# A change to a kernel

A Trainium2 kernel in raw Bass. Each change is traced through the code before it is run; then its result is given, and at the end why.

## The inputs

The reference program's inputs, by name, type and shape:

~~~text
x: float32 [3125, 256]
src: int32 [50000]
dst: int32 [50000]
edge_type_8: int32 [50000]
edge_weight: float32 [50000]
L0_gnn_weight: float32 [8, 8192]
L0_ffn_gamma: float32 [256]
L0_ffn_beta: float32 [256]
L0_ffn_Wr: float32 [256, 8]
L0_ffn_br: float32 [8]
L0_ffn_W1: float32 [8, 256, 512]
L0_ffn_b1: float32 [8, 512]
L0_ffn_W2: float32 [8, 512, 256]
L0_ffn_b2: float32 [8, 256]
~~~

## The kernel

This version passes the check below. Parts that the changes do not touch are left out, as marked.

~~~python
from contextlib import ExitStack
import numpy as np
import concourse.bass as bass
from concourse import mybir
F32 = mybir.dt.float32
F32R = mybir.dt.float32r
I32 = mybir.dt.int32
U32 = mybir.dt.uint32
ALU = mybir.AluOpType
ACT = mybir.ActivationFunctionType
AX = mybir.AxisListType
P = 128
N, D = 3125, 256
E = 50000
R = 8
NB = 8
SB = D // NB
X, H = 8, 512
DC, HC = D // P, H // P
EPS = 1e-5
TN = 125
NT = N // TN
GT = 3
NG = NT // GT
PAD = GT - 1
SLOT = P
COLS = GT * SLOT
FULL = N // P
REST = N - FULL * P
YB = 4
HALVES = 2 * X
STAGES = 6
EC = (E + P - 1) // P
EB = (EC + P - 1) // P
QC = 4
SHORTEST = 2
LEAST = (4, 3, 3)
ECP = EC + QC * max(LEAST)
RING = 4
LAG = 2
THIRD = 21846
NEVER = 4096
FAR = 1.0e4
ORDER = [24, 22, 23, 21, 0, 20, 19, 1, 18, 17, 2, 16, 15, 3, 14, 13, 4, 12, 11, 5, 10, 9, 6, 8, 7]
PIECES = (4, 3, 3)
PARTS = {(0, "up"): (0, 0), (0, "down"): (0, 1), (1, "up"): (0, 2), (1, "down"): (0, 3),
         (2, "up"): (1, 0), (2, "down"): (1, 1), (3, "up"): (1, 2),
         (3, "down"): (2, 0), (4, "up"): (2, 1), (4, "down"): (2, 2)}
assert all(a <= b for a, b in zip(PIECES, LEAST)) and ECP <= EB * P and len(PARTS) % 2 == 0
assert NT * TN == N and NG * GT + 1 == NT and sorted(ORDER) == list(range(NT))
def build_program(nc, x, src, dst, rel, norm, gnn_w, gamma, beta, wr, br, w1, b1, w2, b2,
                  starts_f, starts_i, least, out):
    y = nc.dram_tensor("y_rows", [N * R, D], F32).ap()
    y_nodes = y.rearrange("(n r) d -> n (r d)", r=R)
    top = ExitStack()
    with top:
        def sb(stack, name, shape, dt=F32):
            return stack.enter_context(nc.sbuf_tensor(name, shape, dt))
        def sem(name):
            return top.enter_context(nc.semaphore(name))
        bank = [top.enter_context(nc.psum_tensor(f"bank{i}", [P, 512], F32)) for i in range(8)]
        row_t = sb(top, "row_t", [P, ECP], I32)
        dst_t = sb(top, "dst_t", [P, ECP])
        norm_t = sb(top, "norm_t", [P, ECP])
        ident = sb(top, "ident", [P, P])
        iota = sb(top, "iota", [P, TN])
        starts = sb(top, "starts", [P, NT])
# ... lines 68 to 70 left out
        turns_s = sb(top, "turns_s", [1, 2], I32)
        gam = sb(top, "gam", [P, DC])
        bet = sb(top, "bet", [P, DC])
        wr_s = sb(top, "wr_s", [P, DC, X])
        br_s = sb(top, "br_s", [P, X])
        b1_s = sb(top, "b1_s", [P, X, HC])
        b2_s = sb(top, "b2_s", [X, D])
        iota8 = sb(top, "iota8", [P, X])
        zero_r = sb(top, "zero_r", [P, TN + 1], F32R)
        mv = sb(top, "mv", [P, FULL + 1, 2])
        rs = sb(top, "rs", [P, FULL + 1])
        rt = sb(top, "rt", [P, FULL + 1])
        ve = sb(top, "ve", [P, FULL + 1])
        with ExitStack() as staging:
            w_stage = sb(staging, "w_stage", [P, STAGES, DC * H])
        hh = sb(top, "hh", [P, 2, HC, COLS], F32R)
        with ExitStack() as staging:
            hidden = sb(staging, "hidden", [P, 2, HC, COLS])
        hl = sb(top, "hl", [P, 2, HC, COLS], F32R)
        with ExitStack() as early:
            xall = sb(early, "xall", [P, FULL + 1, D])
            stat_x = sb(early, "stat_x", [P, FULL + 1, 6])
            xnorm = sb(early, "xnorm", [P, 2, D])
            wbh = sb(early, "wbh", [P, DC, R, P], F32R)
            wbl = sb(early, "wbl", [P, DC, R, P], F32R)
            xph = sb(early, "xph", [P, 2, DC, P], F32R)
            xpl = sb(early, "xpl", [P, 2, DC, P], F32R)
            ybuf = sb(early, "ybuf", [P, YB, R, DC, P])
            wraw = sb(early, "wraw", [P, DC, R, P])
            e_src = sb(early, "e_src", [P, EB, P], I32)
            e_dst = sb(early, "e_dst", [P, EB, P], I32)
            e_rel = sb(early, "e_rel", [P, EB, P], I32)
            e_norm = sb(early, "e_norm", [P, EB, P])
            rowf = sb(early, "rowf", [P, EB, P])
            dstf = sb(early, "dstf", [P, EB, P])
            diag = sb(early, "diag", [P, 2 * EB, P])
            iota_t = sb(early, "iota_t", [NT, EC])
            hit = sb(early, "hit", [NT, EC])
            hit2 = sb(early, "hit2", [NT, EC])
            ones = sb(early, "ones", [P, NT])
            mnmx = sb(early, "mnmx", [P, 2, EB])
            ends = sb(early, "ends", [NT, 2])
            least_s = sb(early, "least_s", [NT, 1])
            lohi = sb(early, "lohi", [NT, 4])
            lohi_i = sb(early, "lohi_i", [NT, 2], I32)
        w1h = sb(top, "w1h", [P, DC, X, H], F32R)
        w1l = sb(top, "w1l", [P, DC, X, H], F32R)
        w2h = sb(top, "w2h", [P, HC, X, D], F32R)
        w2l = sb(top, "w2l", [P, HC, X, D], F32R)
        gath = sb(top, "gath", [P, QC * RING, D])
        idx = sb(top, "idx", [P, QC * RING], I32)
        m_s = sb(top, "m_s", [P, 2 * QC, TN])
        iota_s = sb(top, "iota_s", [P, TN])
        xtf = sb(top, "xtf", [P, DC, COLS])
        xth = sb(top, "xth", [P, 2, DC, COLS], F32R)
        xtl = sb(top, "xtl", [P, 2, DC, COLS], F32R)
        xz = sb(top, "xz", [P, GT, D])
        x1 = sb(top, "x1", [P, 2, GT, D])
        stat = sb(top, "stat", [P, GT, 6])
        logit = sb(top, "logit", [P, GT, X])
        mx8 = sb(top, "mx8", [P, GT, X])
        ix8 = sb(top, "ix8", [P, GT, X], U32)
        ixf = sb(top, "ixf", [P, GT, X])
        dlt = sb(top, "dlt", [P, GT])
        tnh = sb(top, "tnh", [P, GT])
        w12 = sb(top, "w12", [P, 2, GT])
        wfull = sb(top, "wfull", [P, GT, X])
        wft = xtf[0:X, :, :].rearrange("p c n -> p (c n)")
        ld_edge = sem("ld_edge")
        ld_x = [sem(f"ld_x{i}") for i in range(5)]
        ld_wb = sem("ld_wb")
        ld_small = sem("ld_small")
        ld_w = [sem(f"ld_w{i}") for i in range(STAGES)]
        pool_const = sem("pool_const")
        fill = sem("fill")
        edge_f = sem("edge_f")
        diag_rdy = sem("diag_rdy")
        pe_edge = sem("pe_edge")
        span_col = sem("span_col")
# ... lines 150 to 166 left out
        idx_rdy = sem("idx_rdy")
        land = [sem(f"land{i}") for i in range(RING)]
        landed = sem("landed")
        m_used = sem("m_used")
        m_rdy = sem("m_rdy")
# ... lines 172 to 201 left out
        def place_of(g, k):
            return 0 if isinstance(g, int) and g == 0 else g * GT + (k - PAD)
        def count(g, k):
            return PAD if isinstance(g, int) and g == 0 else g * GT + k
        def use_of(g, i):
            return i + 1 if isinstance(g, int) and g == 0 else g * 4 + i
        def outputs(g, e, k, tiles):
            return (PAD * X if isinstance(g, int) and g == 0 else g * (GT * X)) + (e * tiles + k)
        def part_of(engine, g, k, part, parts):
            n = engine.value_load(span_n[0:1, bass.ds(place_of(g, k), 1)], min_val=SHORTEST if parts == 1 else min(LEAST), max_val=NEVER)
            return n if parts == 1 else (n + part) // 4 if parts == 4 else ((n + part) * THIRD) // (1 << 16)
        block = top.enter_context(nc.Block())
        def hidden_bank(e, hc, tiles):
            if tiles == GT or e == 0:
                return bank_h[(e + hc) % 3], 2 if e == 0 and hc < 2 else 3
            five = [*bank_h, *bank_o[1:3]]
            return five[(e * HC + hc) % 5], 2 if e == 1 else 5
        def y_stored(engine):
            for i in range(YB):
                engine.wait_ge(y_st[i], 16 * (FULL // YB) + (32 if i == FULL % YB else 0))
        def half(h):
            e, stage = h // 2, w_stage[:, h % STAGES, :]
            if h % 2 == 0:
                return w1_v[e], stage.rearrange("p (c h) -> p c h", c=DC), w1h[:, :, e, :], w1l[:, :, e, :]
            return w2_v[e], stage.rearrange("p (c d) -> p c d", c=HC), w2h[:, :, e, :], w2l[:, :, e, :]
        @block.sync
        def _(sp):
# ... lines 229 to 238 left out
            for r, (a, t) in zip(rows, arrays):
                sp.dma_start(t[:, 0:eb_full, :],
                             r[0:eb_full * P].rearrange("(b t) p -> t b p", t=P)).then_inc(ld_edge, 16)
            sp.wait_ge(fill, 2)
            sp.dma_start(xall[0:REST, FULL, :], x[FULL * P:N, :]).then_inc(ld_x[4], 16)
            for r, (a, t) in zip(rows, arrays):
                sp.dma_start(t[0:eb_rest, eb_full, :], r[eb_full * P:full_rows]).then_inc(ld_edge, 16)
                sp.dma_start(t[eb_rest:eb_rest + 1, eb_full, 0:rest_e],
                             a[full_rows * P:E].rearrange("(a n) -> a n", a=1)).then_inc(ld_edge, 16)
            def store_y(t, j):
                sp.wait_ge(y_ev_a, t * 2 + 2)
                sp.wait_ge(y_ev_v, t * 2 + 2)
                sp.dma_start(y_nodes[bass.ds(t * P, P), :],
                             ybuf[:, j, :, :, :].rearrange("p r c g -> p (r c g)")).then_inc(y_st[j], 16)
            def load_half(h):
                there, stage, _, _ = half(h)
                sp.dma_start(stage, there).then_inc(ld_w[h % STAGES], 16)
# ... lines 256 to 268 left out
            def load_xin(g, k):
                start = sp.value_load(starts_r[0:1, bass.ds(place_of(g, k), 1)], min_val=0, max_val=N - TN)
                sp.dma_start(xz[0:TN, k, :], x[bass.ds(start, TN), :]).then_inc(ld_xin[k], 16)
# ... lines 272 to 277 left out
            def store_out(g, par, tiles):
                for k in range(tiles):
                    sp.wait_ge(y2_add, outputs(g, X - 1, k, tiles) + (GT + 1))
                    start = sp.value_load(starts_r[0:1, bass.ds(place_of(g, k), 1)], min_val=0, max_val=N - TN)
                    sp.dma_start(out[bass.ds(start, TN), :], x1[0:TN, par, k, :]).then_inc(st_out[k], 16)
            def load_group(g):
                sp.wait_ge(t_made, g * 4 - 2)
                for k in range(GT):
                    load_xin(g, k)
# ... lines 287 to 298 left out
        def _(pool):
            pool.memset(ident[:, :], 0.0).then_inc(pool_const, 1)
            pool.wait_ge(pool_const, 1)
            pool.affine_select(out=ident[:, :], in_=ident[:, :], compare_op=ALU.not_equal, fill=1.0,
                               base=0, pattern=[[-1, P]], channel_multiplier=1).then_inc(pool_const, 1)
            pool.iota(iota[:, :], pattern=[[1, TN]], base=0, channel_multiplier=0,
                      allow_small_or_imprecise_dtypes=True).then_inc(pool_const, 1)
            pool.iota(iota8[:, :], pattern=[[1, X]], base=0, channel_multiplier=0,
                      allow_small_or_imprecise_dtypes=True).then_inc(pool_const, 1)
            pool.iota(iota_t[:, :], pattern=[[1, EC]], base=0, channel_multiplier=0,
                      allow_small_or_imprecise_dtypes=True).then_inc(pool_const, 1)
            pool.wait_ge(wb_h, 1)
            pool.tensor_tensor(wbl[:, :, :, :], wraw[:, :, :, :], wbh[:, :, :, :], ALU.subtract).then_inc(wb_l, 1)
            pool.wait_ge(table_rdy, 1)
            pool.wait_ge(span_rdy, 1)
            turns = pool.value_load(turns_s[0:1, 1:2], min_val=NT * SHORTEST // RING, max_val=NEVER * NT)
            col = pool.alloc_register("col")
            left = pool.alloc_register("left")
            at = pool.alloc_register("at")
            pool.reg_mov(at, 0)
            pool.reg_load(col, span_lo[0:1, 0:1])
            pool.reg_load(left, span_n[0:1, 0:1])
            y_stored(pool)
            def gather_batch(turn, j, first=False):
                if not (isinstance(turn, int) and turn == 0):
                    pool.wait_ge(m_used, (turn * RING + (j + 2 - RING)) * QC + 1)
                c = pool.snap(col, min_val=0, max_val=ECP - QC)
                own = slice(QC * j, QC * j + QC)
                pool.tensor_copy(idx[:, own], row_t[:, bass.ds(c, QC)]).then_inc(idx_rdy, 1)
                pool.reg_add(col, col, QC)
                pool.reg_sub(left, left, 1)
                with pool.If_eq(left, 0):
                    pool.reg_add(at, at, 1)
                    a = pool.snap(at, min_val=0, max_val=NT)
                    pool.reg_load(col, span_lo[0:1, bass.ds(a, 1)])
                    pool.reg_load(left, span_n[0:1, bass.ds(a, 1)])
                pool.wait_ge(idx_rdy, turn * RING + j + 1)
                if not first:
                    pool.wait_ge(land[(j - LAG) % RING], (turn + (1 if j >= LAG else 0)) * (16 * QC))
                pool.sem_inc(landed, 1)
                for s in range(QC * j, QC * j + QC):
                    pool.indirect_dma_start(
                        out=gath[:, s, :], out_offset=None, in_=y,
                        in_offset=bass.IndirectOffsetOnAxis(ap=idx[:, s:s + 1], axis=0),
                    ).then_inc(land[j], 16)
            for j in range(RING):
                gather_batch(0, j, j < LAG)
            with pool.Fori(1, turns) as turn:
                for j in range(RING):
                    gather_batch(turn, j)
            for j in range(LAG):
                pool.wait_ge(land[RING - LAG + j], turns * (16 * QC))
                pool.sem_inc(landed, 1)
            for j in range(RING):
                pool.wait_ge(land[j], turns * (16 * QC))
        @block.tensor
        def _(pe):
            def split_mm(outp, stat_h, stat_l, mov_h, mov_l, start, stop):
                pe.matmul(outp, stat_h, mov_h, start=start, stop=False)
                pe.matmul(outp, stat_h, mov_l, start=False, stop=False)
                return pe.matmul(outp, stat_l, mov_h, start=False, stop=stop)
            pe.sem_inc(y2_mm, GT + PAD * X)
            pe.sem_inc(acc_rdy, PAD)
            pe.sem_inc(b_mm, PAD)
            pe.sem_inc(t_made, 1)
            pe.sem_inc(m_used, QC + 1)
            pe.wait_ge(pool_const, 2)
            pe.wait_ge(edge_f, 3)
            for b, t in enumerate((rowf, dstf, e_norm)):
                for k in range(EB):
                    last = pe.transpose(bank[b][:, k * P:(k + 1) * P], t[:, k, :], ident[:, :])
                last.then_inc(pe_edge, 1)
            for i in range(2 * EB):
                pe.wait_ge(diag_rdy, i + 1)
                pe.matmul(bank[6 + i // EB][0:NT, (i % EB) * P:(i % EB + 1) * P], ones[:, :],
                          diag[:, i, :], start=True, stop=True).then_inc(pe_edge, 1)
            def make_y(t, par):
                pe.wait_ge(xhat_rdy, t + 1)
                if not (isinstance(t, int) and t < 2):
                    pe.wait_ge(xp_l, t - 1)
                for c in range(DC):
                    last = pe.transpose(bank_tp[par][:, c * P:(c + 1) * P],
                                        xnorm[:, par, c * P:(c + 1) * P], ident[:, :])
                last.then_inc(xp_t, 1)
            def mul_y(t, par):
                pe.wait_ge(xp_l, t + 1)
                for u in range(4):
                    c, half = u // 2, u % 2
                    if not (isinstance(t, int) and t == 0):
                        pe.wait_ge(y_ev_v if half else y_ev_a, t * 2 + c - 1)
                    split_mm(bank_y[u][:, :], xph[:, par, c, :], xpl[:, par, c, :],
                             wbh[:, c, 4 * half:4 * half + 4, :].rearrange("p r g -> p (r g)"),
                             wbl[:, c, 4 * half:4 * half + 4, :].rearrange("p r g -> p (r g)"),
                             True, True).then_inc(y_mm, 1)
            def tile_y(t, j):
                if not (isinstance(t, int) and t == FULL):
                    make_y(t + 1, (j + 1) % 2)
                mul_y(t, j % 2)
# ... lines 397 to 407 left out
            for i in range(2):
                last = pe.transpose(bank[6][0:1, i * 32:i * 32 + NT], lohi[:, 2 + i:3 + i], ident[0:NT, 0:NT])
            last.then_inc(pe_edge, 1)
            batch = pe.alloc_register("pe_batch")
            slot = pe.alloc_register("pe_slot")
            pe.reg_mov(batch, 0)
            def sum_part(g, k, part, parts, m_set):
# ... lines 415 to 420 left out
                with pe.Fori(0, n):
                    b = pe.snap(batch, min_val=0, max_val=NEVER * NT)
                    pe.reg_alu(slot, batch, RING - 1, ALU.bitwise_and)
                    s = pe.snap(slot, min_val=0, max_val=RING - 1)
                    pe.wait_ge(landed, b + 1 + LAG)
                    for j in range(QC):
                        pe.wait_ge(m_rdy, b * QC + j + 1)
                        pe.matmul(bank_acc[0:TN, 0:D], m_s[:, m_set * QC + j, :],
                                  gath[:, bass.ds(s * QC + j, 1), :].rearrange("p a d -> p (a d)"),
                                  start=False, stop=False, skip_group_check=True).then_inc(m_used, 1)
                    pe.reg_add(batch, batch, 1)
                if part == parts - 1:
                    pe.wait_ge(ld_xin[k], g * 16 + 16)
                    pe.matmul(bank_acc[0:TN, 0:D], ident[0:TN, 0:TN], xz[0:TN, k, :], start=False, stop=True,
                              skip_group_check=True).then_inc(acc_rdy, 1)
            def t_free(g, i):
                if not (isinstance(g, int) and g == 0 and i == 0):
                    pe.wait_ge(t_read, use_of(g, i))
            def turn_over(g, first, tiles):
                pe.wait_ge(z_rdy, g + 1)
                t_free(g, first // 2)
                for k in range(first, min(first + 2, tiles)):
                    for c in range(DC):
                        at = (k - first) * D + c * P
                        last = pe.transpose(bank_t[:, at:at + TN], xz[0:TN, k, c * P:(c + 1) * P], ident[0:TN, 0:TN])
                last.then_inc(t_made, 1)
            def route(g, tiles):
                use = (tiles + 1) // 2
                t_free(g, use)
                pe.wait_ge(xt_rdy, g * GT + GT)
                for k in range(tiles):
                    for c in range(DC):
                        last = pe.matmul(bank_t[0:TN, k * X:(k + 1) * X], xtf[:, c, k * SLOT:k * SLOT + TN],
                                         wr_s[:, c, :], start=(c == 0), stop=(c == DC - 1))
                last.then_inc(t_made, 1)
            def turn_weights(g, tiles):
                t_free(g, (tiles + 1) // 2 + 1)
                pe.wait_ge(wf_rdy, g + 1)
                for k in range(tiles):
                    last = pe.transpose(bank_t[0:X, k * SLOT:k * SLOT + TN], wfull[0:TN, k, :], ident[0:TN, 0:TN])
                last.then_inc(t_made, 1)
            def bias2(g, tiles):
                pe.wait_ge(wft_rdy, g + 1)
                for k in range(tiles):
                    pe.wait_ge(y2_add, outputs(g, 0, k, tiles) + (GT + 1))
                    pe.matmul(bank_o[k][0:TN, 0:D], wft[:, k * SLOT:k * SLOT + TN], b2_s[:, :],
                              start=True, stop=True).then_inc(b_mm, 1)
            def up(g, par, e, tiles):
                cols = tiles * SLOT
                if e == 0:
                    pe.wait_ge(xt_rdy, g * GT + GT)
                for hc in range(HC):
                    bank_of, back = hidden_bank(e, hc, tiles)
                    if not (isinstance(g, int) and g * X * HC + e * HC + hc < back):
                        pe.wait_ge(h_act, g * (X * HC) + (e * HC + hc + 1 - back))
                    for c in range(DC):
                        f = slice(hc * P, (hc + 1) * P)
                        last = split_mm(bank_of[:, 0:cols], w1h[:, c, e, f], w1l[:, c, e, f],
                                        xth[:, par, c, 0:cols], xtl[:, par, c, 0:cols], c == 0, c == DC - 1)
                    last.then_inc(h_mm, 1)
            def down(g, e, tiles):
                pe.wait_ge(h_split, g * (X * HC) + e * HC + HC)
                if e == 0 and not (isinstance(g, int) and g == 0):
                    pe.wait_ge(y2_add, g * (GT * X) + GT)
                for k in range(tiles):
                    if e == 1:
                        pe.wait_ge(b_add, count(g, k) + 1)
                    elif e:
                        pe.wait_ge(y2_add, outputs(g, e - 1, k, tiles) + (GT + 1))
                    for hc in range(HC):
                        f = slice(k * SLOT, k * SLOT + TN)
                        last = split_mm(bank_o[k][0:TN, 0:D], hh[:, e % 2, hc, f], hl[:, e % 2, hc, f],
                                        w2h[:, hc, e, :], w2l[:, hc, e, :], hc == 0, hc == HC - 1)
                    last.then_inc(y2_mm, 1)
            def experts(g, par, tiles, ahead):
                for e in range(X):
                    for place in ("up", "down"):
# ... lines 498 to 500 left out
                        if place == "up":
# ... lines 502 to 509 left out
                            elif ahead:
                                up(g + 1, 1 - par, 0, ahead)
                        else:
                            if e == 0:
                                turn_weights(g, tiles)
# ... lines 515 to 531 left out
        def _(act):
# ... lines 533 to 554 left out
            def part_of_y(t, par):
                act.wait_ge(xp_t, t + 1)
                act.activation(xph[:, par, :, :].rearrange("p c n -> p (c n)"), bank_tp[par][:, 0:D],
                               ACT.Copy).then_inc(xp_h, 1)
            def copy_y(t, j, u):
                act.wait_ge(y_mm, t * 4 + u + 1)
                act.activation(ybuf[:, j, 0:4, u // 2, :], bank_y[u][:, :].rearrange("p (r g) -> p r g", g=P),
                               ACT.Copy).then_inc(y_ev_a, 1)
            def tile_y(i, j):
                t = i * YB + j
                if not (isinstance(t, int) and t == FULL):
                    if not (isinstance(t, int) and t == 0):
                        act.wait_ge(y_mm, t * 4)
                    part_of_y(t + 1, (j + 1) % 2)
                if not (isinstance(t, int) and t < YB):
                    act.wait_ge(y_st[j], i * 16)
                copy_y(t, j, 0)
                copy_y(t, j, 2)
            part_of_y(0, 0)
            for t in range(YB):
                tile_y(0, t)
            with act.Fori(1, FULL // YB - 1) as i:
                for j in range(YB):
                    tile_y(i, j)
            for t in range(FULL - YB, FULL + 1):
                tile_y(t // YB, t % YB)
            y_stored(act)
            def high_part(h):
                _, stage, high, _ = half(h)
                act.wait_ge(ld_w[h % STAGES], 16 * (h // STAGES + 1))
                act.activation(high, stage, ACT.Copy).then_inc(w_h, 1)
            def take_x1(g, par, k):
                act.wait_ge(acc_rdy, count(g, k) + 1)
                if not (isinstance(g, int) and g < 2):
                    act.wait_ge(st_out[k], g * 16)
                act.activation(x1[0:TN, par, k, :], bank_acc[0:TN, 0:D], ACT.Copy).then_inc(x1_rdy, 1)
            def gelu(g, e, tiles):
                cols = tiles * SLOT
                if not (isinstance(g, int) and g == 0 and e < 2):
                    if e:
                        act.wait_ge(y2_mm, outputs(g, e - 1, 0, tiles) + GT)
                    else:
                        act.wait_ge(y2_mm, outputs(g, 0, 0, tiles) + (GT - 1 if isinstance(g, int) and g == 1 else 0))
                for hc in range(HC):
                    bank_of, _ = hidden_bank(e, hc, tiles)
                    act.wait_ge(h_mm, g * (X * HC) + e * HC + hc + 1)
                    act.activation(hidden[:, e % 2, hc, 0:cols], bank_of[:, 0:cols], ACT.Gelu,
                                   bias=b1_s[:, e, hc:hc + 1])
                    act.activation(hh[:, e % 2, hc, 0:cols], bank_of[:, 0:cols], ACT.Gelu,
                                   bias=b1_s[:, e, hc:hc + 1]).then_inc(h_act, 1)
            def tanh_of_gap(g, tiles):
                act.wait_ge(dlt_rdy, g + 1)
                act.activation(tnh[0:TN, 0:tiles], dlt[0:TN, 0:tiles], ACT.Tanh, scale=0.5).then_inc(tnh_rdy, 1)
            def experts(g, par, tiles, ahead):
                def take(e, place):
                    k, part = PARTS.get((e, place), (GT, 0))
                    if k < ahead and part == PIECES[k] - 1:
                        take_x1(g + 1, 1 - par, k)
                for e in range(X):
# ... lines 614 to 619 left out
                    take(e, "down")
            act.sem_inc(x1_rdy, PAD)
            act.wait_ge(ld_small, 16 * n_small)
            for h in range(HALVES):
# ... lines 624 to 637 left out
        def _(dve):
            seq = dve.alloc_register("dve_steps")
            dve.reg_mov(seq, 0)
            def chain(*steps):
                for step in steps:
                    step().then_inc(dve_seq, 1)
                    dve.reg_add(seq, seq, 1)
                    dve.wait_ge(dve_seq, dve.snap(seq, min_val=0, max_val=1 << 20))
                    dve.sem_inc(dve_go, 1)
# ... lines 647 to 659 left out
            def each(tiles, f):
                def step():
                    for k in range(tiles):
                        last = f(k)
                    return last
                return step
            def first_statistics(rows, tiles, source, stat):
                chain(each(tiles, lambda k: dve.bn_stats(stat[0:rows, k, :], source(k))))
            def rest_of_statistics(rows, tiles, stat, a=1.0, b=EPS):
                chain(
                    each(tiles, lambda k: dve.bn_aggr(mv[0:rows, k, :], stat[0:rows, k, :])),
                    lambda: dve.tensor_scalar(ve[0:rows, 0:tiles], mv[0:rows, 0:tiles, 1], a, b, ALU.mult,
                                              ALU.add),
                    *rsqrt_steps(rows, tiles),
                )
            def centre(rows, k, source, target):
                return dve.tensor_scalar(target, source, mv[0:rows, k, 0:1], rs[0:rows, k:k + 1],
                                         ALU.subtract, ALU.mult)
# ... lines 678 to 681 left out
            dve.memset(wraw[:, :, :, :], 0.0).then_inc(fill, 1)
            dve.memset(e_src[:, EB - 1, :], 0)
            dve.memset(e_rel[:, EB - 1, :], 0)
            dve.memset(e_dst[:, EB - 1, :], N - 1)
            dve.memset(xall[:, FULL, :], 0.0)
            dve.memset(e_norm[:, EB - 1, :], 0.0).then_inc(fill, 1)
            dve.memset(ones[:, :], 1.0)
            dve.memset(zero_r[:, :].bitcast(F32), 0.0)
            dve.memset(span_lo[:, :], 0)
            dve.memset(span_n[:, :], NEVER)
            def make_spans():
                dve.wait_ge(pe_edge, 3 + 2 * EB)
                dve.wait_ge(ld_small, 16 * n_small)
                chain(
                    lambda: dve.tensor_scalar(ends[:, 1:2], ends[:, 0:1], float(TN), None, ALU.add),
                    lambda: dve.tensor_scalar(hit[:, :], bank[7][0:NT, 0:EC], ends[:, 0:1], None, ALU.is_ge),
                    lambda: dve.scalar_tensor_tensor(out=hit[:, :], in0=bank[6][0:NT, 0:EC], scalar=ends[:, 1:2],
                                                     in1=hit[:, :], op0=ALU.is_lt, op1=ALU.mult),
                    lambda: dve.scalar_tensor_tensor(out=hit2[:, :], in0=iota_t[:, :], scalar=1.0, in1=hit[:, :],
                                                     op0=ALU.add, op1=ALU.mult),
                    lambda: dve.tensor_reduce(lohi[:, 1:2], hit2[:, :], AX.X, ALU.max),
                    lambda: dve.scalar_tensor_tensor(out=hit2[:, :], in0=hit[:, :], scalar=-FAR, in1=iota_t[:, :],
                                                     op0=ALU.mult, op1=ALU.add),
                    lambda: dve.tensor_reduce(lohi[:, 0:1], hit2[:, :], AX.X, ALU.min),
                    lambda: dve.tensor_scalar(lohi[:, 2:3], lohi[:, 0:1], FAR, float(EC - 1), ALU.add, ALU.min),
                    lambda: dve.scalar_tensor_tensor(out=lohi[:, 3:4], in0=lohi[:, 1:2], scalar=QC - 1.0, in1=lohi[:, 2:3],
                                                     op0=ALU.add, op1=ALU.subtract),
                    lambda: dve.tensor_scalar(lohi_i[:, 0:1], lohi[:, 3:4], least_s[:, 0:1], None, ALU.max),
                    lambda: dve.tensor_scalar(lohi_i[:, 1:2], lohi_i[:, 0:1], 2, None, ALU.arith_shift_right),
                )
                dve.tensor_copy(lohi[:, 3:4], lohi_i[:, 1:2]).then_inc(span_col, 1)
                dve.wait_ge(pe_edge, 4 + 2 * EB)
                dve.tensor_copy(span_lo[:, 0:NT], bank[6][0:1, 0:NT])
                chain(
                    lambda: dve.tensor_reduce(hit[0:1, 0:1], bank[6][0:1, 32:32 + NT], AX.X, ALU.add),
                    lambda: dve.tensor_scalar(turns_s[:, 0:1], hit[0:1, 0:1], RING - 1.0, None, ALU.add),
                    lambda: dve.tensor_scalar(turns_s[:, 1:2], turns_s[:, 0:1], RING.bit_length() - 1, None,
                                              ALU.arith_shift_right),
                )
                dve.tensor_copy(span_n[:, 0:NT], bank[6][0:1, 32:32 + NT]).then_inc(span_rdy, 1)
                dve.wait_ge(span_rdy, 1)
                dve.wait_ge(table_rdy, 1)
            def loaded_x(k):
                if k % (FULL // 4) == 0:
                    dve.wait_ge(ld_x[k // (FULL // 4)], 16)
                return xall[:, k, :]
            first_statistics(P, FULL + 1, loaded_x, stat_x)
            dve.wait_ge(ld_edge, 16 * 12)
            dve.tensor_copy(rowf[:, :, :], e_src[:, :, :])
            dve.tensor_copy(dstf[:, :, :], e_dst[:, :, :]).then_inc(edge_f, 1)
            dve.wait_ge(edge_f, 1)
            dve.tensor_reduce(mnmx[:, 0, :], dstf[:, :, :], AX.X, ALU.min)
            dve.tensor_reduce(mnmx[:, 1, :], dstf[:, :, :], AX.X, ALU.max).then_inc(edge_f, 1)
            dve.scalar_tensor_tensor(out=rowf[:, :, :], in0=rowf[:, :, :], scalar=float(R), in1=e_rel[:, :, :],
                                     op0=ALU.mult, op1=ALU.add).then_inc(edge_f, 1)
            dve.wait_ge(edge_f, 3)
            dve.wait_ge(pool_const, 5)
            for i in range(2 * EB):
                dve.tensor_scalar(diag[:, i, :], ident[:, :], mnmx[:, i // EB, i % EB:i % EB + 1], None,
                                  ALU.mult).then_inc(diag_rdy, 1)
            rest_of_statistics(P, FULL + 1, stat_x)
            def normalise_x(t, par):
                if not (isinstance(t, int) and t < 2):
                    dve.wait_ge(xp_t, t - 1)
                at = bass.ds(t, 1)
                dve.tensor_scalar(xnorm[:, par, :], xall[:, at, :].rearrange("p a d -> p (a d)"),
                                  mv[:, at, 0], rs[:, at], ALU.subtract, ALU.mult).then_inc(xhat_rdy, 1)
            def low_part(t, par):
                dve.wait_ge(xp_h, t + 1)
                dve.tensor_tensor(xpl[:, par, :, :].rearrange("p c n -> p (c n)"), bank_tp[par][:, 0:D],
                                  xph[:, par, :, :].rearrange("p c n -> p (c n)"), ALU.subtract).then_inc(xp_l, 1)
            def copy_y(t, j, u):
                dve.wait_ge(y_mm, t * 4 + u + 1)
                dve.tensor_copy(ybuf[:, j, 4:8, u // 2, :],
                                bank_y[u][:, :].rearrange("p (r g) -> p r g", g=P)).then_inc(y_ev_v, 1)
            def tile_y(i, j):
                t = i * YB + j
                if not (isinstance(t, int) and t + 2 > FULL):
                    normalise_x(t + 2, j % 2)
                if not (isinstance(t, int) and t + 1 > FULL):
                    low_part(t + 1, (j + 1) % 2)
                if not (isinstance(i, int) and i == 0):
                    dve.wait_ge(y_st[j], i * 16)
                copy_y(t, j, 1)
                copy_y(t, j, 3)
            normalise_x(0, 0)
            normalise_x(1, 1)
            low_part(0, 0)
            for j in range(YB):
                tile_y(0, j)
            with dve.Fori(1, FULL // YB - 1) as i:
                for j in range(YB):
                    tile_y(i, j)
            for t in range(FULL - YB, FULL + 1):
                tile_y(t // YB, t % YB)
            make_spans()
            y_stored(dve)
            for t in (xth, xtl):
                gaps = t[:, :, :, :].rearrange("p a c (k s) -> p (a c k) s", s=SLOT)[:, :, TN:SLOT]
                last = dve.memset(gaps.bitcast(F32), 0.0)
            last.then_inc(early_done, 1)
            def low_part_of_half(h):
                _, stage, high, low = half(h)
                dve.wait_ge(w_h, h + 1)
                dve.tensor_tensor(low, stage, high, ALU.subtract).then_inc(w_l, 1)
            batch = dve.alloc_register("dve_batch")
            ecol = dve.alloc_register("dve_col")
            left = dve.alloc_register("dve_left")
            dve.reg_mov(batch, 0)
            def match_batch(m_set, again):
                b = dve.snap(batch, min_val=0, max_val=NEVER * NT)
                c = dve.snap(ecol, min_val=0, max_val=ECP - QC)
                if not again:
                    dve.wait_ge(m_used, b * QC + 1)
                for j in range(QC):
                    if again:
                        dve.wait_ge(m_used, b * QC + (j + 2))
                    dve.tensor_scalar(m_s[:, m_set * QC + j, :], iota_s[:, :], dst_t[:, bass.ds(c + j, 1)],
                                      norm_t[:, bass.ds(c + j, 1)], ALU.is_equal, ALU.mult).then_inc(m_rdy, 1)
                dve.reg_add(batch, batch, 1)
                dve.reg_add(ecol, ecol, QC)
            def match_first(g, k, part, m_set):
                if part == 0:
                    dve.reg_load(ecol, span_lo[0:1, bass.ds(place_of(g, k), 1)])
                    if not (isinstance(g, int) and g == 0):
                        dve.wait_ge(m_rdy, dve.snap(batch, min_val=1, max_val=NEVER * NT) * QC)
                    dve.tensor_scalar(iota_s[:, :], iota[:, :], starts[:, bass.ds(place_of(g, k), 1)], None,
                                      ALU.add).then_inc(iota_rdy, 1)
                    dve.wait_ge(iota_rdy, count(g, k) + 1)
                    dve.sem_inc(dve_go, 1)
                match_batch(m_set, False)
            def match_rest(g, k, part, parts, m_set):
                dve.reg_mov(left, part_of(dve, g, k, part, parts))
                with dve.If_ne(left, 1):
                    with dve.Fori(1, dve.snap(left, min_val=2, max_val=NEVER)):
                        match_batch(m_set, True)
                    dve.sem_inc(dve_go, 1)
            def both_statistics(g, par, tiles):
                dve.wait_ge(x1_rdy, g * GT + GT)
                first_statistics(TN, tiles, lambda k: x1[0:TN, par, k, :], stat)
                rest_of_statistics(TN, tiles, stat, 1.0 + EPS, EPS * EPS)
            def normalise(g, par, tiles):
                each(tiles, lambda k: centre(TN, k, x1[0:TN, par, k, :], xz[0:TN, k, :]))().then_inc(z_rdy, 1)
            def activations(g, par, first, tiles):
                last_k = min(first + 2, tiles)
                dve.wait_ge(t_made, use_of(g, first // 2) + 1)
                for k in range(first, last_k):
                    for c in range(DC):
                        at = (k - first) * D + c * P
                        last = dve.tensor_scalar(xtf[:, c, k * SLOT:k * SLOT + TN], bank_t[:, at:at + TN],
                                                 gam[:, c:c + 1], bet[:, c:c + 1], ALU.mult, ALU.add)
                last.then_inc(t_read, 1)
                dve.wait_ge(t_read, use_of(g, first // 2) + 1)
                for k in range(first, last_k):
                    f = slice(k * SLOT, k * SLOT + TN)
                    last = dve.tensor_copy(xth[:, par, :, f], xtf[:, :, f])
                chain(lambda: last)
                for k in range(first, last_k):
                    f = slice(k * SLOT, k * SLOT + TN)
                    dve.tensor_tensor(xtl[:, par, :, f], xtf[:, :, f], xth[:, par, :, f], ALU.subtract).then_inc(xt_rdy, 1)
            def rank(g, tiles):
                use = (tiles + 1) // 2
                dve.wait_ge(t_made, use_of(g, use) + 1)
                for k in range(tiles):
                    last = dve.tensor_tensor(logit[0:TN, k, :], bank_t[0:TN, k * X:(k + 1) * X], br_s[0:TN, :], ALU.add)
                last.then_inc(t_read, 1)
                dve.wait_ge(t_read, use_of(g, use) + 1)
                dve.sem_inc(dve_go, 1)
                chain(
                    each(tiles, lambda k: dve.max(mx8[0:TN, k, :], logit[0:TN, k, :])),
                    each(tiles, lambda k: dve.max_index(ix8[0:TN, k, :], mx8[0:TN, k, :], logit[0:TN, k, :])),
                )
# ... lines 854 to 856 left out
            def weigh(g, tiles):
                dve.wait_ge(tnh_rdy, g + 1)
                if not (isinstance(g, int) and g == 0):
                    dve.wait_ge(y2_add, g * (GT * X) + GT)
                chain(
                    lambda: (dve.tensor_scalar(w12[0:TN, 0, 0:tiles], tnh[0:TN, 0:tiles], 0.5, 0.5, ALU.mult, ALU.add),
                             dve.tensor_scalar(w12[0:TN, 1, 0:tiles], tnh[0:TN, 0:tiles], -0.5, 0.5, ALU.mult, ALU.add))[1],
                    lambda: (each(tiles, lambda k: dve.tensor_scalar(
                        wfull[0:TN, k, :], iota8[0:TN, :], ixf[0:TN, k, 0:1], w12[0:TN, 0, k:k + 1],
                        ALU.is_equal, ALU.mult))(),
                        each(tiles, lambda k: dve.tensor_scalar(
                            logit[0:TN, k, :], iota8[0:TN, :], ixf[0:TN, k, 1:2], w12[0:TN, 1, k:k + 1],
                            ALU.is_equal, ALU.mult))())[1],
                )
                dve.tensor_tensor(wfull[0:TN, 0:tiles, :], wfull[0:TN, 0:tiles, :], logit[0:TN, 0:tiles, :],
                                  ALU.add).then_inc(wf_rdy, 1)
            def take_weights(g, tiles):
                use = (tiles + 1) // 2 + 1
                dve.wait_ge(t_made, use_of(g, use) + 1)
                for k in range(tiles):
                    last = dve.tensor_copy(wft[:, k * SLOT:k * SLOT + TN], bank_t[0:X, k * SLOT:k * SLOT + TN])
                last.then_inc(wft_rdy, 1)
                dve.wait_ge(wft_rdy, g + 1)
                dve.sem_inc(t_read, 1)
            def add_bias2(g, par, tiles):
                for k in range(tiles):
                    dve.wait_ge(b_mm, count(g, k) + 1)
                    dve.wait_ge(y2_add, outputs(g, 0, k, tiles) + (GT + 1))
                    dve.tensor_tensor(x1[0:TN, par, k, :], bank_o[k][0:TN, 0:D], x1[0:TN, par, k, :],
                                      ALU.add).then_inc(b_add, 1)
            def low_parts(g, e, tiles):
                cols = tiles * SLOT
                for hc in range(HC):
                    dve.wait_ge(h_act, g * (X * HC) + e * HC + hc + 1)
                    dve.tensor_tensor(hl[:, e % 2, hc, 0:cols], hidden[:, e % 2, hc, 0:cols],
                                      hh[:, e % 2, hc, 0:cols], ALU.subtract).then_inc(h_split, 1)
            def add(g, par, e, tiles):
                for k in range(tiles):
                    dve.wait_ge(y2_mm, outputs(g, e, k, tiles) + (GT + 1))
                    if e == 1:
                        dve.wait_ge(b_add, count(g, k) + 1)
                    elif e:
                        dve.wait_ge(y2_add, outputs(g, e - 1, k, tiles) + (GT + 1))
                    dve.scalar_tensor_tensor(out=x1[0:TN, par, k, :], in0=bank_o[k][0:TN, 0:D],
                                             scalar=wfull[0:TN, k, e:e + 1], in1=x1[0:TN, par, k, :],
                                             op0=ALU.mult, op1=ALU.add).then_inc(y2_add, 1)
            places = [at for at in PARTS]
            def begin_part(g, i, tiles):
                if i < len(places) and PARTS[places[i]][0] < tiles:
                    match_first(g, *PARTS[places[i]], i % 2)
            def experts(g, par, tiles, ahead, ahead2):
                def match(e, place):
                    k, part = PARTS.get((e, place), (GT, 0))
                    if k < ahead:
                        i = places.index((e, place))
                        match_rest(g + 1, k, part, PIECES[k], i % 2)
                        begin_part(g + 1, i + 1, ahead)
# ... lines 914 to 958 left out
def kernel(x, src, dst, edge_type_8, edge_weight, L0_gnn_weight, L0_ffn_gamma, L0_ffn_beta, L0_ffn_Wr, L0_ffn_br,
# ... lines 960 to 972 left out
    aps = {name: nc.dram_tensor(f"in_{name}", a.shape, mybir.dt.from_np(a.dtype), kind="ExternalInput").ap()
           for name, a in ins.items()}
    out = nc.dram_tensor("out_x", (N, D), F32, kind="ExternalOutput").ap()
# ... lines 976 to 979 left out
~~~

## The check

Each version is built for the chip and then run in the instruction-level simulator with its race detector on. The run must end, and the outputs must be finite and agree with the reference within bounds. A version can fail by a data race, a semaphore race, a deadlock, NaN or inf, wrong values, a read of memory that it has not written, or a refusal by the build. The simulator fills memory that was never written with NaN and refuses most reads of bytes that still belong to an earlier tile. The race detector takes semaphore waits and drains, with what follows from them, as order. Queue order serves between TensorE's matmuls and transposes, except in the row-tile case below; on another engine it does not order a compute instruction's write after an earlier compute instruction's read, whatever the distance. It also counts as data races, when nothing orders them, two engines on one PSUM bank and 32-partition quadrant, reads included; two matmuls from different row tiles of one tiling mode into one bank and quadrant; and two Pool instructions in which different Q7 cores both read or both write the same 16 partitions, the cores being counted from each operand's start partition. A wait on an engine's compute instruction covers its earlier compute instructions. Most reads of SBUF or PSUM bytes last written under another tensor's name are refused, padding included.

## Change 1, to the kernel above

~~~diff
--- before.py
+++ after.py
@@ -23,8 +23,8 @@
 GT = 3
 NG = NT // GT
 PAD = GT - 1
-SLOT = P
-COLS = GT * SLOT
+SLOT = TN
+COLS = GT * SLOT + GT * SLOT % 2
 FULL = N // P
 REST = N - FULL * P
 YB = 4
@@ -37,7 +37,7 @@
 LEAST = (4, 3, 3)
 ECP = EC + QC * max(LEAST)
 RING = 4
-LAG = 2
+LAG = 1
 THIRD = 21846
 NEVER = 4096
 FAR = 1.0e4
@@ -333,10 +333,11 @@
                     pool.reg_load(col, span_lo[0:1, bass.ds(a, 1)])
                     pool.reg_load(left, span_n[0:1, bass.ds(a, 1)])
                 pool.wait_ge(idx_rdy, turn * RING + j + 1)
-                if not first:
-                    pool.wait_ge(land[(j - LAG) % RING], (turn + (1 if j >= LAG else 0)) * (16 * QC))
-                pool.sem_inc(landed, 1)
                 for s in range(QC * j, QC * j + QC):
+                    if s == QC * j + QC // 2:
+                        if not first:
+                            pool.wait_ge(land[(j - LAG) % RING], (turn + (1 if j >= LAG else 0)) * (16 * QC))
+                        pool.sem_inc(landed, 1)
                     pool.indirect_dma_start(
                         out=gath[:, s, :], out_offset=None, in_=y,
                         in_offset=bass.IndirectOffsetOnAxis(ap=idx[:, s:s + 1], axis=0),
@@ -466,7 +467,7 @@
                     pe.matmul(bank_o[k][0:TN, 0:D], wft[:, k * SLOT:k * SLOT + TN], b2_s[:, :],
                               start=True, stop=True).then_inc(b_mm, 1)
             def up(g, par, e, tiles):
-                cols = tiles * SLOT
+                cols = tiles * SLOT + tiles * SLOT % 2
                 if e == 0:
                     pe.wait_ge(xt_rdy, g * GT + GT)
                 for hc in range(HC):
@@ -589,7 +590,7 @@
                     act.wait_ge(st_out[k], g * 16)
                 act.activation(x1[0:TN, par, k, :], bank_acc[0:TN, 0:D], ACT.Copy).then_inc(x1_rdy, 1)
             def gelu(g, e, tiles):
-                cols = tiles * SLOT
+                cols = tiles * SLOT + tiles * SLOT % 2
                 if not (isinstance(g, int) and g == 0 and e < 2):
                     if e:
                         act.wait_ge(y2_mm, outputs(g, e - 1, 0, tiles) + GT)
@@ -726,19 +727,6 @@
                     dve.wait_ge(ld_x[k // (FULL // 4)], 16)
                 return xall[:, k, :]
             first_statistics(P, FULL + 1, loaded_x, stat_x)
-            dve.wait_ge(ld_edge, 16 * 12)
-            dve.tensor_copy(rowf[:, :, :], e_src[:, :, :])
-            dve.tensor_copy(dstf[:, :, :], e_dst[:, :, :]).then_inc(edge_f, 1)
-            dve.wait_ge(edge_f, 1)
-            dve.tensor_reduce(mnmx[:, 0, :], dstf[:, :, :], AX.X, ALU.min)
-            dve.tensor_reduce(mnmx[:, 1, :], dstf[:, :, :], AX.X, ALU.max).then_inc(edge_f, 1)
-            dve.scalar_tensor_tensor(out=rowf[:, :, :], in0=rowf[:, :, :], scalar=float(R), in1=e_rel[:, :, :],
-                                     op0=ALU.mult, op1=ALU.add).then_inc(edge_f, 1)
-            dve.wait_ge(edge_f, 3)
-            dve.wait_ge(pool_const, 5)
-            for i in range(2 * EB):
-                dve.tensor_scalar(diag[:, i, :], ident[:, :], mnmx[:, i // EB, i % EB:i % EB + 1], None,
-                                  ALU.mult).then_inc(diag_rdy, 1)
             rest_of_statistics(P, FULL + 1, stat_x)
             def normalise_x(t, par):
                 if not (isinstance(t, int) and t < 2):
@@ -766,6 +754,19 @@
                 copy_y(t, j, 3)
             normalise_x(0, 0)
             normalise_x(1, 1)
+            dve.wait_ge(ld_edge, 16 * 12)
+            dve.tensor_copy(rowf[:, :, :], e_src[:, :, :])
+            dve.tensor_copy(dstf[:, :, :], e_dst[:, :, :]).then_inc(edge_f, 1)
+            dve.wait_ge(edge_f, 1)
+            dve.tensor_reduce(mnmx[:, 0, :], dstf[:, :, :], AX.X, ALU.min)
+            dve.tensor_reduce(mnmx[:, 1, :], dstf[:, :, :], AX.X, ALU.max).then_inc(edge_f, 1)
+            dve.scalar_tensor_tensor(out=rowf[:, :, :], in0=rowf[:, :, :], scalar=float(R), in1=e_rel[:, :, :],
+                                     op0=ALU.mult, op1=ALU.add).then_inc(edge_f, 1)
+            dve.wait_ge(edge_f, 3)
+            dve.wait_ge(pool_const, 5)
+            for i in range(2 * EB):
+                dve.tensor_scalar(diag[:, i, :], ident[:, :], mnmx[:, i // EB, i % EB:i % EB + 1], None,
+                                  ALU.mult).then_inc(diag_rdy, 1)
             low_part(0, 0)
             for j in range(YB):
                 tile_y(0, j)
@@ -777,8 +778,7 @@
             make_spans()
             y_stored(dve)
             for t in (xth, xtl):
-                gaps = t[:, :, :, :].rearrange("p a c (k s) -> p (a c k) s", s=SLOT)[:, :, TN:SLOT]
-                last = dve.memset(gaps.bitcast(F32), 0.0)
+                last = dve.memset(t[:, :, :, SLOT:COLS:2 * SLOT].bitcast(F32), 0.0)
             last.then_inc(early_done, 1)
             def low_part_of_half(h):
                 _, stage, high, low = half(h)
@@ -885,7 +885,7 @@
                     dve.tensor_tensor(x1[0:TN, par, k, :], bank_o[k][0:TN, 0:D], x1[0:TN, par, k, :],
                                       ALU.add).then_inc(b_add, 1)
             def low_parts(g, e, tiles):
-                cols = tiles * SLOT
+                cols = tiles * SLOT + tiles * SLOT % 2
                 for hc in range(HC):
                     dve.wait_ge(h_act, g * (X * HC) + e * HC + hc + 1)
                     dve.tensor_tensor(hl[:, e % 2, hc, 0:cols], hidden[:, e % 2, hc, 0:cols],
~~~

### Trace

1. The diff, in order.
   - `SLOT = TN` (128 to 125) and `COLS = GT * SLOT + GT * SLOT % 2` (384 to 376) resize `hh`, `hidden`, `hl`, `xtf`, `xth`, `xtl`, and move the offsets into `wft` and `bank_t`.
   - `LAG` goes 2 to 1: the first batches, the PE wait on `landed`, the tail.
   - `gather_batch`: the `land` wait and `sem_inc(landed)` move between the second and third gather.
   - `cols` gains an odd-count pad in `up`, `gelu` and `low_parts`.
   - DVE edge block (`edge_f`, `mnmx`, `diag_rdy`) moves after `normalise_x(1, 1)`.
   - The gap memset of `xth`/`xtl` becomes `t[:, :, :, SLOT:COLS:2 * SLOT]`.

2. Pad columns. Group 0 has one tile, so `cols` is 125 + 1 = 126; later groups have three, so 375 + 1 = 376. The memset slice 125:376:250 gives columns 125 and 375. Is each padded read written first? Group 0 reads column 125 of `xth`/`xtl` parity 0, and three-tile groups read 375; both are zeroed in both parities. In a three-tile group column 125 is tile 1's first, and `xth[:, par, :, f]` rewrites it. Both writers are DVE, and the `chain` waits on `dve_seq` in `both_statistics` stand between them and cover the memset.

3. Hidden columns. `up` fills `bank_of[:, 0:cols]`, at most 376 of 512 fp32, and `gelu` and `low_parts` use the same `cols`. `down` reads `k * 125` to `k * 125 + 125`, at most 375. A start of 125 * 4 = 500 bytes is a multiple of 4, which is the Trainium skill's SBUF rule for operand starts. `wft` reaches column 375 of 752, and `bank_t` in `turn_weights` ends at column 375. These places close.

4. Gather with LAG 1. Batch n waits `m_used >= (n - 2) * 4 + 1`. The seed is 5, so batch n - 4 consumed gives 5 + 4(n - 3) = 4n - 7, the same number. At turn 0, j 0 is `first`; j 1 waits `land[0] >= 64`. At turn 5, j 0 waits `land[3] >= 320`, which is batch 19 landed, and j 3 waits `land[2] >= 384`, batch 22. The n-th increment of `landed` thus certifies batch n - 2, counting batches from 0. PE waits `landed >= b + 2`, so batch b has landed.

5. Could this gather wait on itself? Batch n needs batch n - 4 consumed, which needs the half-way increment of batch n - 3, earlier on the Pool queue. The tail waits `land[3] >= turns * 64` and adds the last increment, for 4 * turns + 1 in all; the final batch needs at most that. The moved wait concerns another ring slot than the one being filled. No cycle appears.

6. Moved DVE block. Its waits `ld_edge >= 192`, `edge_f` 1 and 3 and `pool_const >= 5` travel with it. `normalise_x(0, 0)` and `(1, 1)` wait on nothing from PE, since `t < 2`. PE still takes `edge_f >= 3`, then `diag_rdy`, before `make_y`. The block still precedes `low_part(0, 0)`, the first DVE step there that needs `xp_h`. Nothing in the printed lines blocks.

7. Layout, since `hh` and `hl` shrink. `w_stage` is [P, 6, 1024] fp32: 6 * 4096 = 24576 bytes per partition. Its `staging` stack closes and `hh` starts at the same place. `hidden` follows, is released, and `hl` takes its place. Before: `hh` and `hl` take 2 * 4 * 384 * 4 = 12288 bytes each, together 24576, exactly `w_stage`. After: 2 * 4 * 376 * 4 = 12032 each, together 24064. The next allocation is `xall` in `early`, and once `early` closes, `w1h`. Both now begin 512 bytes before the end of `w_stage`.

8. Does something keep those 512 bytes apart? They are the last 128 floats of stage 5, the target of `load_half(5)` through `sp.dma_start(stage, there).then_inc(ld_w[h % STAGES], 16)`. They are also `xall[:, 0, 0:128]` and `w1h[:, 0, 0, 0:128]`. No wait in the printed lines was written for that pair: the former layout kept the tensors disjoint.

9. Following `w1h`: `high_part(0)` waits only for `ld_w[0]`, 16, then writes `w1h[:, :, 0, :]`, which includes the shared 512 bytes. The DMA of half 5 writes them too and increments `ld_w[5]`. ACT reaches its wait on `ld_w[5]` only in `high_part(5)`, after that write. `y_stored(act)` waits for the y stores on `y_st`, not on `ld_w[5]`. The Trainium skill's DMA page says two DMAs are not ordered by sharing a queue; only the full semaphore count shows that data landed. Hence, if half 5 is issued behind the y stores, the ACT write and the DMA write into these bytes are unordered.

10. Where `load_half(5)` is issued is in left-out lines (256 to 268), so two placements are possible. If early, its write also falls on `xall[:, 0, 0:128]`, which `first_statistics` reads after waiting only on `ld_x[0]`, and `normalise_x(0, 0)` reads again later. If late, behind waits ordering it after those reads, the conflict of step 9 remains. Should it wait for ACT's `w_h`, it would instead overwrite finished `w1h` weights, but six stages point to six loads in flight.

11. Further effects: `high_part(5)` reads stage 5 after `high_part(0)` has put `w1h` values into its tail, a read of bytes last written under another name. Half 11 reuses stage 5 and would damage `w1h` expert 0 again. These come later than the first conflicting accesses.

12. Weighing: the padding, the gather lag and the moved edge block hold. The smaller `hh` and `hl` no longer cover `w_stage`, so its last 512 bytes share storage with `xall` and then `w1h`. The first fault to be met is forecast as two unordered accesses to that strip, with a refused read under another name as runner-up and wrong weights third.

Verdict before the run: it fails with a data race (chance of passing: 6 in 100).

### Result

The version failed with a data race.

~~~text
RaceCondition: Single-core race (core 0)
WRITE(w_stage) without proper synchronization with prior op READ(xall) which is DVE instruction #11, but this WRITE is only synchronized with DVE instructions through #6. The current op is SDMA packets on HWDGE queue of SP (qSPDynamicHW) engines 0,1,2,3,4,5,6,7,8,9,10,11,12,13,14,15 (#22 on engine 0).
Prior Instruction I-8696 : DVE BNStats wait:S[ld_x0]>=16 out=[dt.float32@stat_x_set:[[150, 128], [1, 6]]] in=[dt.float32@xall_set:[[6400, 128], [1, 256]]] 
Current Instruction I-80 :  SP DMACopy out=[dt.float32@w_stage_set+5120:[[6144, 128], [256, 4], [1, 256]]] in=[dt.float32@in_w2_set+262144:[[256, 128], [32768, 4], [1, 256]]] queue=qSPDynamicHW mode=Copy oob_is_err=True cce_op=AluOpType.bypass single_packet=False ant_dge_precooked=True  update:S[ld_w5]+=16
~~~

## Trying a fix

Steps 7, 8 and 10 found it: I-80 is `load_half(5)`, synchronized through DVE #6, the `fill` memset; I-8696, DVE #11, reads `xall`'s first row. `hh`, `hidden` and `hl` must span `w_stage`'s 24576 bytes again; restoring their 384-column rows also preserves their former stage positions.

~~~diff
--- before.py
+++ after.py
@@ -84,8 +84,8 @@
         with ExitStack() as staging:
             w_stage = sb(staging, "w_stage", [P, STAGES, DC * H])
-        hh = sb(top, "hh", [P, 2, HC, COLS], F32R)
+        hh = sb(top, "hh", [P, 2, HC, GT * P], F32R)
         with ExitStack() as staging:
-            hidden = sb(staging, "hidden", [P, 2, HC, COLS])
-        hl = sb(top, "hl", [P, 2, HC, COLS], F32R)
+            hidden = sb(staging, "hidden", [P, 2, HC, GT * P])
+        hl = sb(top, "hl", [P, 2, HC, GT * P], F32R)
         with ExitStack() as early:
             xall = sb(early, "xall", [P, FULL + 1, D])
~~~

With rows of 384, `hh` and `hl` fill 24576 bytes, so `xall` and `w1h` start behind stage 5. Printed accesses stop at `cols`, at most 376, so the eight spare columns stay unread; the total does not exceed the first kernel's. The packed `SLOT`, padded reads and `LAG` 1 remain. The main risk is a second fault hidden by this early race, perhaps an odd F32R start at 125 or something in left-out lines. Chance of passing: 85 in 100.

The patched version passed the check.

The run confirms that the repair clears this race and lets the whole check pass, though no chip ran the patched version. It cures the overlap by layout and adds no wait. `SLOT`, the padded `cols`, `LAG` 1 and the moved edge block stay; what is given up is the shorter rows of `hh`, `hidden` and `hl`. The three changed lines were run together, so none is proven alone. The try's "must span" is too strong: 512 unused bytes allocated between `hl` and `xall` would also keep `xall` and `w1h` off `w_stage`, though that was not run.

## Why change 1 failed

The rule, from the code and the message, is that accesses to shared bytes, of which at least one writes, must be ordered, as by a wait and what follows from it, even when the sharing comes only from a closed stack. Before the change no wait was needed here: `hh` and `hl` together were exactly as long as `w_stage`, and that equality alone kept `xall` and `w1h` off its last stage.

A chip would be harmed: the load can overwrite tile 0 of `xall` or be overwritten by it.

The trace in hindsight. Step 7 decided it, with the 512-byte strip, and steps 8 and 10 carried it to the accesses that met.

Steps 8 to 10 rested on the left-out placement of `load_half(5)`. Step 10 offered the `xall` pair conditionally, and the run met that pair first. "six stages point to six loads in flight" was a guess: the run shows half 5 issued early, without showing the other five.

Step 9's ACT write into `w1h` and step 11's stale read and half 11 damage were not reached in the failing run. None of these conflicts is in the patched version, since `w1h` too starts beyond `w_stage`. The padding, gather and moved-block conclusions of steps 2 to 6 are consistent with its pass, as it keeps those changes.

To carry over. When a constant shrinks a tensor that was laid over a closed staging tensor, add up the bytes of the replacements against the staging tensor, and check which next allocation slides into its tail while the staging tensor is still being written or read.
